# A change to a kernel

A Trainium2 kernel in raw Bass. Each change is traced through the code before it is run; then its result is given, and at the end why.

## The inputs

From the reference program:

~~~python
kernel_name = 'mk_adaln_d1_jaxref_r4_9f3fa3'
~~~

The reference program's inputs, by name, type and shape:

~~~text
L0_attn_x: float32 [1, 4096, 256]
L0_attn_mem: float32 [64, 256]
L0_attn_wq: float32 [256, 256]
L0_attn_wk: float32 [256, 256]
L0_attn_wv: float32 [256, 256]
L0_attn_wo: float32 [256, 256]
L0_attn_w1: float32 [1024, 256]
L0_attn_b1: float32 [1024]
L0_attn_w2: float32 [256, 1024]
L0_attn_b2: float32 [256]
L0_attn_lin1: float32 [256, 256]
L0_attn_lin2: float32 [256, 256]
L0_attn_alpha: float32 []
L0_attn_theta: float32 []
L0_ffn_wg: float32 [64, 256]
L0_ffn_shared_w1: float32 [1536, 256]
L0_ffn_shared_w2: float32 [256, 768]
L0_ffn_expert_w1: float32 [64, 1536, 256]
L0_ffn_expert_w2: float32 [64, 256, 768]
L0_c: float32 [1, 256]
L0_wmod: float32 [256, 1536]
~~~

## The kernel

This version passes the check below. Parts that the changes do not touch are left out, as marked.

~~~python
import math
from contextlib import ExitStack
import concourse.bass as bass
from concourse import mybir
F32 = mybir.dt.float32
F32R = mybir.dt.float32r
BF16 = mybir.dt.bfloat16
I32 = mybir.dt.int32
U32 = mybir.dt.uint32
ALU = mybir.AluOpType
ACT = mybir.ActivationFunctionType
AX = mybir.AxisListType.X
P = 128
D = 256
DC = D // P
HID = 1024
HC = HID // P
# ... lines 18 to 20 left out
TOKENS = 4096
TILES = TOKENS // P
CH = 512
TPC = CH // P
CHUNKS = TOKENS // CH
E = 64
TOPK = 8
HELD = 3
FFN = 768
FC = FFN // P
CAP = 160
CAP_B = CAP - P
HALF = CAP // 2
ROW = D + E + 1
# ... lines 35 to 39 left out
def wait_past(engine, sem, value):
    if isinstance(value, int) and value <= 0:
        return
    engine.wait_ge(sem, value)
def wait_apart(engine, sem, value, passed):
    engine.wait_ge(sem, value)
    engine.sem_inc(passed, 1)
# ... lines 47 to 66 left out
def inverse_sqrt(dve, done, calls, y, var, t):
# ... lines 68 to 76 left out
    for k, op in enumerate(ops):
        op().then_inc(done, 1)
        dve.wait_ge(done, calls * RSQRT_OPS + k + 1)
def shared_buffers(nc, ctx, inner):
    def sb(where, name, shape, dt=F32):
        return where.enter_context(nc.sbuf_tensor(name, shape, dt))
    return {
        "mod": sb(ctx, "mod", [P, 6, D]),
        "ident": sb(ctx, "ident", [P, P]),
        "early": sb(ctx, "early", [P, HC * CH]),
        "last_row": sb(ctx, "last_row", [P, TPC, ROW]),
        "last_index": sb(ctx, "last_index", [P, TPC, TOPK], U32),
        "w1T": [sb(inner, f"w1T_{part}", [P, DC, HID], F32R) for part in ("high", "low")],
        "w2T": [sb(inner, f"w2T_{part}", [P, HC, D], F32R) for part in ("high", "low")],
        "b1c": sb(inner, "b1c", [P, HC]),
        "b2c": sb(inner, "b2c", [P, DC]),
        "pair": [sb(inner, f"pair_{part}", [P, HC, P], F32R) for part in ("high", "low")],
# ... lines 94 to 96 left out
def cut(pair, *at):
    return tuple(t[at] for t in pair)
def memory_stage(nc, T, buf, psum, S):
    with ExitStack() as ctx:
        def sb(name, shape, dt=F32):
            return ctx.enter_context(nc.sbuf_tensor("a_" + name, shape, dt))
# ... lines 103 to 114 left out
        step = sb("step", [P, 1])
# ... lines 116 to 119 left out
        fill = sb("fill", [P, 2, ROW])
# ... lines 121 to 149 left out
        h = flat(buf["last_row"][:])[:, 0:HID]
        e_sum = flat(buf["last_row"][:])[:, HID:HID + D]
        gp = sb("gp", [P, HID])
        hT = buf["pair"]
# ... lines 154 to 174 left out
        LAST = TILES
        def tiles(eng, body):
            for n in range(4):
                body(n, n, n // 2)
            with eng.Fori(1, TILES // 4) as i:
                for q in range(4):
                    body(i * 4 + q, q, i * 2 + q // 2)
            body(LAST, 0, LAST // 2)
        slots = T["slots"].rearrange("(e r) d -> r e d", e=E)
        CLEARED = E // (TILES // 2)
        def known(n, least):
            return not isinstance(n, int) or n >= least
# ... lines 187 to 190 left out
        def _(sp):
# ... lines 192 to 218 left out
            def step(n, p):
                sp.wait_ge(S("xn"), n) if known(n, 1) else sp.wait_ge(S("xm"), 1)
                sp.dma_start(x_in[p][:], x_rows[bass.ds((n + 1) * P, P), :]).then_inc(S(f"x_in{p}"), 16)
                keep_xT(n)
                keep_swaT(n - 1)
# ... lines 224 to 231 left out
            def clear_slots(i):
                part = bass.ds(i * CLEARED, CLEARED)
                for half, rows in enumerate((P, CAP_B)):
                    sp.dma_start(slots[half * P:half * P + rows, part, :],
                                 fill[0:rows, half, :].unsqueeze(1).to_broadcast([rows, CLEARED, ROW]))\
                        .then_inc(S("slots_out"), 16)
            step(0, 0)
# ... lines 239 to 241 left out
            step(1, 1)
# ... lines 243 to 246 left out
            step(2, 0)
# ... lines 248 to 252 left out
            with sp.Fori(1, TILES // 2 - 1) as i:
                step(i * 2 + 1, 1)
                clear_slots(i)
                step(i * 2 + 2, 0)
# ... lines 257 to 270 left out
        def _(pool):
# ... lines 272 to 305 left out
            pool.tensor_copy(fill[:, :, D + E:ROW].bitcast(I32), slot_id[:].unsqueeze(2)).then_inc(S("fill"), 1)
# ... lines 307 to 310 left out
            def sums(m):
                pool.wait_ge(S("dz"), 2 * m + 2)
                if m is LAST:
# ... lines 314 to 316 left out
            def body(n, q, pairs):
                pool.wait_ge(S("xm_high"), n + 1)
                wait_past(pool, S("dW_mm"), 4 * n - 8)
                pool.tensor_tensor(xms[q][1][:], xm[:], xms[q][0][:].bitcast(F32), ALU.subtract)\
                    .then_inc(S("xm_low"), 1)
                if known(n, 2):
                    if not known(n, 3):
                        pool.wait_ge(S("d_zero"), 1)
                    sums(n - 2)
                pool.wait_ge(S("prec"), n + 1)
                pool.tensor_tensor(prob[:], prob[:], prec[:].unsqueeze(2).to_broadcast([P, HEADS, 2 * P]),
                                   ALU.mult).then_inc(S("prob"), 1)
                pool.wait_ge(S("sg"), n + 1)
                if known(n, 1):
                    wait_past(pool, S("hT_mm"), 2 * n)
                    wait_past(pool, S("h_low"), n)
                    pool.tensor_tensor(h[:], zb[:], sg[:], ALU.mult).then_inc(S("h"), 1)
                pool.wait_ge(S("om"), n + 1)
                pool.wait_ge(S("h"), n + 1)
                pool.tensor_tensor(om[:], h[:], om[:], ALU.mult).then_inc(S("h_om"), 1)
                pool.wait_ge(S("h_om"), n + 1)
                wait_past(pool, S("dz"), 2 * n)
                pool.tensor_tensor(gp[:], om[:], sg[:], ALU.add).then_inc(S("gp"), 1)
                if not known(n, 1):
                    weight_low(6, "w2n_low", dW2, w2n)
                pool.wait_ge(S("e"), n + 1)
                wait_past(pool, S("e_sum"), n)
                pool.tensor_tensor(e_sum[:], e_sum[:], e[:], ALU.add).then_inc(S("e_sum"), 1)
                if known(n, 1) and not known(n, 2):
                    pool.wait_ge(S("stats"), 4)
                    pool.memset(dz_sum[:], 0.0).then_inc(S("d_zero"), 1)
            tiles(pool, body)
# ... lines 349 to 351 left out
        def _(act):
# ... lines 353 to 357 left out
            def turned(n):
# ... lines 359 to 362 left out
                wait_past(act, S("z_mm"), 2 * n)
# ... lines 364 to 378 left out
            def dz_high(m, pm):
                if m is LAST:
# ... lines 381 to 386 left out
                elif not known(m, 2):
                    act.wait_ge(S("stats"), CHUNKS)
# ... lines 389 to 394 left out
            def body(n, q, pairs):
# ... lines 396 to 431 left out
                if n is not LAST:
# ... lines 433 to 441 left out
                for g in range(2):
                    act.wait_ge(S("hT_mm"), 2 * n + g + 1)
                    wait_past(act, S("pred_mm"), n)
                    act.copy(flat(hT[0][:, 4 * g:4 * g + 4, :]), bank(3 + g)).then_inc(S("hT_high"), 1)
                if n is not LAST:
# ... lines 447 to 471 left out
            tiles(act, body)
# ... lines 473 to 475 left out
            act.copy(flat(hT[0][:]), first_xT(buf)).then_inc(S("xT_first_high"), 1)
# ... lines 477 to 486 left out
        def _(dve):
# ... lines 488 to 523 left out
            def turned_low(n):
                dve.wait_ge(S("xT_high"), n + 1)
                wait_past(dve, S("z_mm"), 2 * n)
# ... lines 527 to 561 left out
            def body(n, q, pairs):
# ... lines 563 to 590 left out
                for g in range(2):
                    dve.wait_ge(S("z_mm"), 2 * n + g + 1)
# ... lines 593 to 615 left out
                if n is not LAST:
# ... lines 617 to 622 left out
                if first:
# ... lines 624 to 626 left out
                    dve.tensor_scalar(step[:], theta[:], -1.0, None, ALU.mult).then_inc(S("rates"), 1)
                for g in range(2):
# ... lines 629 to 632 left out
                    dve.tensor_tensor(flat(hT[1][:, 4 * g:4 * g + 4, :]), bank(3 + g),
                                      flat(hT[0][:, 4 * g:4 * g + 4, :]).bitcast(F32), ALU.subtract)\
# ... lines 635 to 638 left out
                if n is not LAST:
# ... lines 640 to 642 left out
                if first:
# ... lines 644 to 647 left out
                    dve.tensor_scalar(b2row[:], b2row[:], step[:, 0:1], None, ALU.mult).then_inc(S("b2row"), 1)
# ... lines 649 to 651 left out
                elif known(n, 3) and not known(n, 4):
                    deviations(1, range(1, CHUNKS))
# ... lines 654 to 657 left out
                dve.scalar_tensor_tensor(out=e[:], in0=bank(7, D), scalar=step[:, 0:1], in1=b2row[:],
# ... lines 659 to 672 left out
            tiles(dve, body)
            error_low(LAST, 0)
            dve.wait_ge(S("xT_first_high"), 1)
            dve.tensor_tensor(flat(hT[1][:]), first_xT(buf), flat(hT[0][:]).bitcast(F32), ALU.subtract)\
# ... lines 677 to 689 left out
            for b, at in ((b1c, slice(0, HC)), (b2c, slice(HC, HC + DC))):
                dve.scalar_tensor_tensor(out=b[:], in0=b[:], scalar=keep[:, 0:1], in1=psum[3][:, at],
# ... lines 692 to 695 left out
        def _(pe):
# ... lines 697 to 740 left out
            def gradient_w1(b, tiles, banks):
                pe.wait_ge(S("xm_low"), b - 1 + len(tiles))
                pe.wait_ge(S("dz_low"), 2 * (b - 1 + len(tiles)))
                for j in range(4):
                    yield j
                    for t, at in enumerate(tiles):
                        ins = mm_split(nc, bank(banks[j]),
                                       cut(xms[at], slice(None), slice((j // 2) * P, (j // 2 + 1) * P)),
                                       cut(dzs[t], slice(None), slice((j % 2) * CH, (j % 2 + 1) * CH)),
                                       t == 0, at == tiles[-1])
# ... lines 751 to 772 left out
            def hidden_layer(n, g, ks):
                for k in ks:
                    ins = mm_split(nc, bank(5 + g), cut(xTs, slice(None), k, slice(None)),
                                   cut(w1T, slice(None), k, slice(g * CH, (g + 1) * CH)), k == 0, k == DC - 1)
                if ks[-1] == DC - 1:
                    ins.then_inc(S("z_mm"), 1)
            def body(n, q, pairs):
# ... lines 780 to 838 left out
                if n is not LAST:
# ... lines 840 to 855 left out
                for k in range(HC):
# ... lines 857 to 860 left out
                    ins = mm_split(nc, bank(7, D), cut(hT, slice(None), k, slice(None)),
                                   cut(w2T, slice(None), k, slice(None)), k == 0, k == HC - 1)
# ... lines 863 to 870 left out
            tiles(pe, body)
            def last_w1(at, t, first, last):
                for j in range(4):
                    ins = mm_split(nc, bank(3 + j),
                                   cut(xms[at], slice(None), slice((j // 2) * P, (j // 2 + 1) * P)),
# ... lines 876 to 913 left out
            for j in range(HC):
                mm(psum[3][:, j:j + 1], dz_sum[:, j * P:(j + 1) * P], ones[:, 0:1], True, True)
            for j in range(DC):
                ins = mm(psum[3][:, HC + j:HC + j + 1], e_sum[:, j * P:(j + 1) * P], ones[:, 0:1], True, True)
            ins.then_inc(S("db_mm"), 1)
def token_stage(nc, T, buf, psum, S):
    with ExitStack() as ctx:
        def sb(name, shape, dt=F32):
            return ctx.enter_context(nc.sbuf_tensor("b_" + name, shape, dt))
# ... lines 923 to 928 left out
        s2T = split("s2T", [P, FC, D])
        before = sb("before", [P, P], BF16)
# ... lines 931 to 937 left out
        hidden = buf["early"][:].rearrange("p (j n) -> p j n", j=HC)
        h2 = split("h2", [P, HC, CH])
# ... lines 940 to 948 left out
        hm = sb("hm", [P, TPC, D])
        hT = sb("hT", [P, DC, CH])
        hTs = split("hT", [P, DC, CH])
# ... lines 952 to 956 left out
        top = sb("top", [P, TPC, TOPK])
        rest = sb("rest", [P, TPC, E])
        chosen = sb("chosen", [P, TPC, E])
        chosen_b = sb("chosen_b", [P, TPC, E], BF16)
        wsum = sb("wsum", [P, TPC])
        wrec = sb("wrec", [P, TPC])
        rank = sb("rank", [P, TPC, E])
# ... lines 964 to 971 stand in the diff
            return nc.tensor.matmul(out, lhsT, rhs, start=first, stop=last, skip_group_check=True)
        def wide(a, n):
            return a.unsqueeze(2).to_broadcast([P, TPC, n])
        def rows_of(a):
            return a.unsqueeze(1).to_broadcast([P, TPC, D])
        def block_of(a, k):
            return a[:, :, k * P:(k + 1) * P]
        def by_tile(a):
            return a.rearrange("p (t n) -> p t n", t=TPC)
        gT, sil, gTs = hidden, [hidden[:, FC + p, :] for p in range(2)], h2
# ... lines 982 to 988 stand in the diff
        s2_raw = hidden[:, 0:FC // 2, :].rearrange("p j n -> p (j n)")
        base = g2
        x_rows = T["x"].rearrange("(c t p) d -> p (c t) d", p=P, t=TPC)
        xT_tiles = T["xT"].rearrange("(c t p) d -> p (c t) d", p=P, t=TPC)
        swaT_tiles = T["swaT"].rearrange("(c t p) d -> p (c t) d", p=P, t=TPC)
        out_rows = T["out"][0:TOKENS, :].rearrange("(c t p) d -> p (c t) d", p=P, t=TPC)
        BANK_Z = range(8)
        BANK_FIRST = [3, 4, 5, 6] + W2T_AT
        BANK_SH = [2, 3, 4, 5, 6, 7, 0, 1, 2, 3, 4, 5]
        BANK_LAST = [3, 4, 2, 1, 7, 0, 5, 6, 3, 4, 2, 1]
# ... lines 999 to 1004 stand in the diff
            def tiles(c):
                return bass.ds(c * TPC, TPC)
            def load_xT(c):
                wait_past(sp, S("xT_low"), c - 1)
                sp.dma_start(xT[:], xT_tiles[:, tiles(c), :]).then_inc(S("xT_in"), 16)
# ... lines 1010 to 1030 left out
            with sp.Fori(1, CHUNKS - 2) as c:
                load_xT(c + 2)
                load_swaT(c + 1)
                store(c)
                load(c + 1)
            load_swaT(CHUNKS - 1)
            store(CHUNKS - 2)
            load(CHUNKS - 1)
            store(CHUNKS - 1)
# ... lines 1040 to 1046 stand in the diff
            sp.wait_ge(S("w1_first"), 16)
            sp.wait_ge(S("x_first"), 16)
        @block.gpsimd
        def _(pool):
            pool.memset(before[:], 1.0)
            pool.memset(every[:], 1.0)
            pool.memset(carry[:], 0.0).then_inc(S("set"), 1)
            pool.wait_ge(S("set"), 1)
            pool.affine_select(out=before[:], in_=before[:], compare_op=ALU.is_gt, fill=0.0, base=0,
                               pattern=[[1, P]], channel_multiplier=-1)
# ... lines 1057 to 1084 stand in the diff
        def _(act):
            def turned_rows(c, banks):
                for g in range(2):
                    act.wait_ge(S("hT_mm"), 2 * c - 1 + g)
                    act.copy(hT[:, :, g * D:(g + 1) * D],
                             bank(banks[g]).rearrange("p (k t) -> p k t", k=DC)).then_inc(S("hT"), 1)
            def late(c):
                act.wait_ge(S("hT"), 2 * c)
# ... lines 1093 to 1100 stand in the diff
                act.copy(gTs[0][:, j, :], gT[:, j, :]).then_inc(S("gT_high"), 1)
            def silu(c, banks, j):
                act.wait_ge(S("sh_mm"), (c - 1) * 2 * FC + 2 * j + 1)
                wait_past(act, S("gT"), (c - 1) * FC + max(j - 1, 0))
                act.activation(sil[j % 2], bank(banks[2 * j]), ACT.Silu).then_inc(S("sil"), 1)
            def late_shared(c, banks):
                for j in range(FC):
                    silu(c, banks, j)
                    if j > 0:
                        gT_high(c, j - 1)
                gT_high(c, FC - 1)
            def x_high(c):
# ... lines 1113 to 1119 stand in the diff
                        wait_past(act, S("so_mm"), 2 * (c - 1))
                        act.activation(hidden[:, j, :], bank((BANK_Z if after else BANK_FIRST)[j]), ACT.Silu, bias=b1c[:, j:j + 1])\
                           .then_inc(S("h2"), 1)
                    if j > 0:
                        act.wait_ge(S("h2"), c * HC + j)
                        wait_past(act, S("om_mm"), 2 * c)
                        act.copy(h2[0][:, j - 1, :], hidden[:, j - 1, :]).then_inc(S("h2_high"), 1)
                if after:
                    turned_rows(c, (0, 1))
                    late(c)
                if not after:
                    act.wait_ge(S("s1_in"), 16 * len(s1_raw))
                    for cols, raw in s1_raw:
                        act.copy(s1_flat[0][:, cols], raw).then_inc(S("s1_high"), 1)
# ... lines 1134 to 1140 stand in the diff
                        wait_past(act, S("mT_mm"), 2 * c)
                        if g == 1:
                            wait_past(act, S("base_out"), (c - 1) * 16)
                        act.activation(block_of(dst, m), by_tile(bank(banks[m])), ACT.Sigmoid)\
                           .then_inc(S("gated"), 1)
                if after and more:
                    late_shared(c, BANK_SH)
            body(0, False, True)
# ... lines 1149 to 1158 stand in the diff
            gT_high(LAST, 1)
            for j in (2, 3, 4):
                silu(LAST, BANK_LAST, j)
            gT_high(LAST, 2)
            turned_rows(CHUNKS, (7, 0))
            gT_high(LAST, 3)
            silu(LAST, BANK_LAST, 5)
            gT_high(LAST, 4)
            late(CHUNKS)
            gT_high(LAST, 5)
            act.copy(buf["last_row"][:, :, 0:D], hm_last[:]).then_inc(S("row_x"), 1)
            late_shared(CHUNKS, BANK_END)
        @block.vector
        def _(dve):
            def clamps():
                dve.tensor_scalar(mod[:, 4, :], mod[:, 4, :], 1.0, None, ALU.add)
                clamp = hm
# ... lines 1176 to 1192 left out
            def h2_low(c):
                for g in range(4):
                    dve.wait_ge(S("h2_high"), c * HC + 2 * g + 2)
# ... lines 1196 to 1198 left out
            def scores(c, at):
                lp = bank(at, TPC * E).rearrange("p (t e) -> p t e", t=TPC)
                dve.wait_ge(S("gate_mm"), c)
                dve.tensor_reduce(lmax[:], lp, AX, ALU.max).then_inc(S("lmax"), 1)
                dve.wait_ge(S("lmax"), c)
                dve.tensor_tensor(lg[:], lp, wide(lmax[:], E), ALU.subtract).then_inc(S("lg"), 1)
# ... lines 1205 to 1211 stand in the diff
                dve.reciprocal(grec[:], gsum[:]).then_inc(S("grec"), 1)
                dve.wait_ge(S("grec"), c)
                dve.tensor_tensor(gate[:], gate[:], wide(grec[:], E), ALU.mult).then_inc(S("gate"), 1)
                wait_apart(dve, S("gate"), c, S("passed_dve"))
                for t in range(TPC):
                    ins = dve.max(top[:, t, :], gate[:, t, :])
                ins.then_inc(S("top"), 1)
                wait_apart(dve, S("top"), c, S("passed_dve"))
                for t in range(TPC):
                    dve.match_replace(out=rest[:, t, :], in_to_replace=top[:, t, :], in_values=gate[:, t, :],
                                      imm_value=-1.0)
                dve.tensor_reduce(wsum[:], top[:], AX, ALU.add).then_inc(S("rest"), 1)
                dve.wait_ge(S("rest"), c)
                dve.tensor_scalar(wsum[:], wsum[:], F32_EPS, None, ALU.max)
                dve.tensor_scalar(chosen_b[:], rest[:], 0.0, None, ALU.is_lt)
                dve.tensor_scalar(chosen[:], rest[:], 0.0, None, ALU.is_lt).then_inc(S("chosen"), 1)
# ... lines 1228 to 1237 stand in the diff
                    dve.tensor_tensor(rank[:, t, :], psum[1][:, D + t * E:D + (t + 1) * E], carry[:], ALU.add)\
                       .then_inc(S("rank"), 1)
                    dve.wait_ge(S("rank"), (c - 1) * TPC + t + 1)
                    dve.tensor_tensor(carry[:], carry[:], psum[1][:, t * E:(t + 1) * E], ALU.add)\
                       .then_inc(S("carry"), 1)
                dve.scalar_tensor_tensor(out=fits[:], in0=rank[:], scalar=float(CAP), in1=chosen[:],
                                         op0=ALU.is_lt, op1=ALU.mult)
                dve.tensor_tensor(slot[:], slot_base[:].unsqueeze(1).to_broadcast([P, TPC, E]), rank[:], ALU.subtract)\
                   .then_inc(S("fits"), 1)
                dve.wait_ge(S("fits"), c)
                dve.tensor_tensor(slot[:], slot[:], fits[:], ALU.mult).then_inc(S("slot"), 1)
                wait_apart(dve, S("slot"), c, S("passed_dve"))
                for t in range(TPC):
# ... lines 1251 to 1258 stand in the diff
                dve.tensor_tensor(g1[:], g1[:], swaT[:], ALU.mult)
                dve.wait_ge(S("gated"), 4 * c + 4)
                dve.tensor_tensor(g2[:], g2[:], om[:], ALU.mult).then_inc(S("parts"), 1)
                dve.wait_ge(S("parts"), c + 1)
                dve.tensor_tensor(g1[:], g1[:], g2[:], ALU.add).then_inc(S("merged"), 1)
            def gT_low(c, j):
                dve.wait_ge(S("gT_high"), (c - 1) * FC + j + 1)
                low(gTs[1][:, j, :], gT[:, j, :], gTs[0][:, j, :]).then_inc(S("gT_low"), 1)
            def gated(c, banks, j):
                dve.wait_ge(S("sil"), (c - 1) * FC + j + 1)
                dve.wait_ge(S("sh_mm"), (c - 1) * 2 * FC + 2 * j + 2)
                wait_past(dve, S("so_mm"), (c - 1) * 2)
                dve.tensor_tensor(gT[:, j, :], bank(banks[2 * j + 1]), sil[j % 2], ALU.mult).then_inc(S("gT"), 1)
            def shared(c, banks):
                for j in range(FC):
# ... lines 1274 to 1276 left out
                gT_low(c, FC - 1)
            def base_rows(c, merges, x2, base=base):
                dve.wait_ge(S("merged"), merges)
                for g in range(2):
                    dve.wait_ge(S("so_mm"), 2 * c - 1 + g)
                    if not isinstance(c, int) or c < CHUNKS:
# ... lines 1283 to 1289 left out
            def residual(c, x2, hm, last):
# ... lines 1291 to 1312 left out
                    wait_past(dve, S("row_x"), c)
                for t in range(TPC):
                    ins = dve.tensor_scalar(hm[:, t, :], x2[:, t, :], moments[:, t, 0:1], rstd[:, t:t + 1],
                                            ALU.subtract, ALU.mult)
                ins.then_inc(S("hn"), 1)
                dve.wait_ge(S("hn"), c + 1)
# ... lines 1319 to 1330 stand in the diff
                        low(s1_flat[1][:, cols], raw, s1_flat[0][:, cols]).then_inc(S("s1_low"), 1)
                    x_low(c + 1)
                for m in range(DC):
                    dve.wait_ge(S("om_mm"), 2 * c + m + 1)
                    wait_past(dve, S("parts"), c)
# ... lines 1336 to 1342 stand in the diff
                if not after:
                    dve.wait_ge(S("s2_high"), 1)
                    low(flat(s2T[1][:]), s2_raw, flat(s2T[0][:])).then_inc(S("s2_low"), 1)
                if more:
                    if after:
                        x_low(c + 1)
                        base_rows(c, c + 1, x2)
                    residual(c, x2, hm, False)
                else:
                    for j in (0, 1):
                        gated(c, BANK_LAST, j)
                    residual(c, x2_last, hm_last, True)
            for g in range(4):
                low(flat(w2T[1][:, 2 * g:2 * g + 2, :]), bank(W2T_AT[g]), flat(w2T[0][:, 2 * g:2 * g + 2, :]))\
# ... lines 1357 to 1366 stand in the diff
            gT_low(LAST, 3)
            scores(CHUNKS, 5)
            gated(LAST, BANK_LAST, 5)
            gT_low(LAST, 4)
            hT_low(CHUNKS)
            gT_low(LAST, 5)
            route(CHUNKS, buf["last_row"])
            slots_of(CHUNKS, buf["last_index"])
            base_rows(CHUNKS - 1, CHUNKS, x2)
            shared(CHUNKS, BANK_END)
            base_rows(CHUNKS, CHUNKS, x2_last, last_base(buf))
        @block.tensor
        def _(pe):
            def turn(out, src):
                return nc.tensor.transpose(out, src, ident[:])
            def turn_rows(c, hm, banks=(0, 1)):
                pe.wait_ge(S("hm"), c)
                for g in range(2):
                    for b in range(4):
                        k, t = b // 2, 2 * g + b % 2
                        ins = turn(psum[banks[g]][:, b * P:(b + 1) * P], hm[:, t, k * P:(k + 1) * P])
                    ins.then_inc(S("hT_mm"), 1)
            def gates(c, at=2):
                pe.wait_ge(S("hT"), 2 * c)
                for t in range(TPC):
                    for k in range(DC):
                        ins = mm(psum[at][:, t * E:(t + 1) * E], hT[:, k, t * P:(t + 1) * P], wgT[:, k, :],
# ... lines 1394 to 1400 left out
            def shared_up(c, banks, step, blocks=range(2 * FC)):
                for i in blocks:
                    j, part = i // 2, i % 2
                    step(i)
                    if i >= 8:
                        pe.wait_ge(S("gT"), (c - 1) * FC + (i - 8) // 2 + 1)
                    col = (FC + j if part == 0 else j) * P
# ... lines 1408 to 1410 left out
                    ins.then_inc(S("sh_mm"), 1)
            def shared_down(c, order=((0, 0, range(FC)), (0, 1, range(FC)), (1, 0, range(FC)), (1, 1, range(FC)))):
                seen = -1
                for g, t, ks in order:
                    for k in ks:
                        if k > seen:
                            pe.wait_ge(S("gT_low"), (c - 1) * FC + max(k, 2) + 1)
                            seen = k
                        ins = mm_split(nc, psum[6 + g][:, t * D:(t + 1) * D],
                                       cut(gTs, slice(None), k, slice((2 * g + t) * P, (2 * g + t + 1) * P)),
                                       cut(s2T, slice(None), k, slice(None)), k == 0, k == FC - 1)
                    if t == 1:
                        ins.then_inc(S("so_mm"), 1)
# ... lines 1424 to 1455 left out
            def gate_of_attention(c, m):
                for k in range(DC):
                    ins = mm(bank(5 + m), linT[:, 0, k, m * P:(m + 1) * P], block_of(swaT, k), k == 0, k == DC - 1)
                ins.then_inc(S("lin_mm"), 1)
            def body(c, after, last=False):
                if after:
                    pe.wait_ge(S("xT_low"), c)
                for j in range(HC):
                    if not after and j >= 4:
# ... lines 1465 to 1467 left out
                    if j == 6 and after:
                        wait_past(pe, S("base_raw"), 2 * c - 2)
                    for k in range(DC):
                        ins = mm_split(nc, bank((BANK_Z if after else BANK_FIRST)[j]), cut(w1T, slice(None), k, slice(j * P, (j + 1) * P)),
                                       [block_of(a, k) for a in xTs], k == 0, k == DC - 1)
                    ins.then_inc(S("z_mm"), 1)
                if not after:
                    pe.wait_ge(S("lin_in"), 16)
                pe.wait_ge(S("swaT_in"), 16 * (c + 1))
                pe.wait_ge(S("h2"), c * HC + 6)
                gate_of_attention(c, 0)
                if after:
                    turn_rows(c, hm)
                pe.wait_ge(S("h2"), c * HC + 7)
                gate_of_attention(c, 1)
                if after:
                    gates(c)
                pe.wait_ge(S("h2"), c * HC + 5)
                for m in range(DC):
                    for k in range(HC):
                        if m == 0 and k % 2 == 0:
                            pe.wait_ge(S("h2_low"), c * 4 + k // 2 + 1)
                        ins = mm_split(nc, bank(3 + m), cut(w2T, slice(None), k, slice(m * P, (m + 1) * P)),
                                       cut(h2, slice(None), k, slice(None)), k == 0, k == HC - 1)
                    ins.then_inc(S("om_mm"), 1)
                if after:
                    ranks(c)
                for k in range(DC):
                    pe.wait_ge(S("om"), 2 * c + k + 1)
                    for m in range(DC):
                        ins = mm(bank((7, 0)[m]), linT[:, 1, k, m * P:(m + 1) * P], block_of(om, k), k == 0, k == DC - 1)
                        if k == DC - 1:
                            ins.then_inc(S("lin_mm"), 1)
                if after and not last:
# ... lines 1502 to 1511 left out
                if last:
                    shared_up(c, BANK_LAST, lambda i: after_merge(c, i), range(4, 2 * FC))
            body(0, False)
# ... lines 1515 to 1517 left out
            body(1, True)
            with pe.Fori(2, CHUNKS - 1) as c:
                body(c, True)
            body(LAST, True, last=True)
            pe.wait_ge(S("gT"), (LAST - 1) * FC + 3)
            turn_rows(CHUNKS, hm_last, (7, 0))
            pe.wait_ge(S("gT"), (LAST - 1) * FC + 4)
            gates(CHUNKS, 5)
            shared_down(LAST, ((0, 0, range(4)), (1, 0, range(4)), (0, 0, range(4, FC)), (1, 0, range(4, FC)),
                               (0, 1, range(FC)), (1, 1, range(FC))))
            shared_up(CHUNKS, BANK_END, lambda i: at_end(CHUNKS, i))
            shared_down(CHUNKS)
def first_rows(buf):
    return flat(buf["mod"][0:HALF, 0:3, :])[:, 0:2 * ROW].rearrange("p (h d) -> p h d", h=2)
# ... lines 1532 to 1535 left out
def scatter_rows(pool, T, row, index, ks, last_slot, done):
    for k in ks:
        for t in range(TPC):
            pool.indirect_dma_start(
                out=T["slots"], out_offset=bass.IndirectOffsetOnAxis(ap=index[:, t, k:k + 1], axis=0),
                in_=row[:, t, :], in_offset=None, bounds_check=last_slot, oob_is_err=False).then_inc(done(k), 16)
def expert_stage(nc, T, buf, psum, S):
    with ExitStack() as ctx:
        def sb(name, shape, dt=F32):
            return ctx.enter_context(nc.sbuf_tensor("c_" + name, shape, dt))
        mod, ident = buf["mod"], buf["ident"]
        w1 = [buf["early"][:, 0:DC * 2 * FFN].rearrange("p (k f) -> p k f", k=DC), sb("w1_1", [P, DC, 2 * FFN])]
        w2 = [sb(f"w2_{p}", [P, FC, D]) for p in range(2)]
        x = [first_rows(buf)] + [sb(f"x{q}", [HALF, 2, ROW])[:] for q in range(1, 4)]
        xT = [sb(f"xT{p}", [P, DC, CAP]) for p in range(2)]
        sil = sb("sil", [P, FC, CAP])
        gT = [sb(f"gT{p}", [P, FC, CAP]) for p in range(2)]
        yT = sb("yT", [P, DC, CAP])
        y = sb("y", [HALF, 2, D])
        H = FC // 2
# ... lines 1556 to 1558 left out
        def experts(eng, step, between=None):
            for n in range(4):
                step(n, n, 1, n // 2 + 1)
            if between:
                between()
            with eng.Fori(1, E // 4) as i:
                for q in range(4):
                    step(i * 4 + q, q, i + 1, i * 2 + q // 2 + 1)
        block = ctx.enter_context(nc.Block())
        @block.sync
        def _(sp):
# ... lines 1570 to 1573 left out
            def step(n, q, rows_in, weights_in):
                p = q % 2
                wait_past(sp, S("added"), (n - 3) * 32)
                if isinstance(n, int) and n >= HELD:
                    sp.wait_ge(S(f"level{n}"), 16 * TPC)
                if not isinstance(n, int) or n >= 1:
                    sp.dma_start(x[q], slot_rows(T, n)).then_inc(S(f"x_in{q}"), 16)
                    load_w2(n - 1, 1 - p)
                    wait_past(sp, S("h_mm"), (n - 1) * 4)
                    sp.dma_start(w1[p][:], T["e1T"][bass.ds(n, 1)].rearrange("a p k f -> p (a k) f"))\
                      .then_inc(S(f"w1_in{p}"), 16)
            def listed():
                for k in range(4, TOPK):
# ... lines 1587 to 1589 left out
            experts(sp, step, listed)
            load_w2(E - 1, 1)
        @block.scalar
        def _(act):
# ... lines 1594 to 1599 left out
            def step(n, q, rows_in, weights_in):
                p = q % 2
                act.wait_ge(S("xT_mm"), n + 1)
                wait_past(act, S("h_mm"), (n - 1) * 4)
                act.copy(flat(xT[p][:]), psum[0][:, 0:DC * CAP]).then_inc(S("xT"), 1)
                if not isinstance(n, int) or n >= 1:
                    y_cols(n - 1)
                for g in range(2):
                    act.wait_ge(S("h_mm"), 4 * n + 2 * g + 1)
                    wait_past(act, S("gT"), 2 * n - 1 + g)
                    act.activation(flat(sil[:, g * H:(g + 1) * H, :]), psum[1 + 2 * g][:, 0:H * CAP], ACT.Silu)\
                       .then_inc(S("sil"), 1)
            experts(act, step)
            y_cols(E - 1)
        @block.vector
        def _(dve):
# ... lines 1616 to 1623 left out
            def step(n, q, rows_in, weights_in):
                p = q % 2
                for g in range(2):
                    dve.wait_ge(S("sil"), 2 * n + g + 1)
                    dve.wait_ge(S("h_mm"), 4 * n + 2 * g + 2)
                    wait_past(dve, S("y_mm"), n - 1)
                    dve.tensor_tensor(flat(gT[p][:, g * H:(g + 1) * H, :]), psum[2 + 2 * g][:, 0:H * CAP],
                                      flat(sil[:, g * H:(g + 1) * H, :]), ALU.mult).then_inc(S("gT"), 1)
                if not isinstance(n, int) or n >= 1:
                    y_rows(n - 1, (q - 1) % 4)
            experts(dve, step)
            y_rows(E - 1, 3)
        @block.gpsimd
        def _(pool):
            last_row = pool.to_reg(TOKENS + CAP - 1)
            def step(n, q, rows_in, weights_in):
                wait_past(pool, S("added"), n * 32)
                wait_apart(pool, S("y"), n + 1, S("passed_pool"))
                for h in range(2):
                    token = x[q][:, h, D + E:ROW].bitcast(U32)
                    pool.indirect_dma_start(
                        out=T["out"], out_offset=bass.IndirectOffsetOnAxis(ap=token, axis=0),
                        in_=y[:, h, :], in_offset=None, bounds_check=last_row, oob_is_err=True,
                        compute_op=ALU.add).then_inc(S("added"), 16)
            last_slot = pool.to_reg(E * CAP - 1)
            scatter_rows(pool, T, buf["last_row"], buf["last_index"], range(HELD, TOPK), last_slot,
                         lambda k: S(f"level{k}"))
            pool.wait_ge(S("base_out"), 16)
            experts(pool, step)
            pool.wait_ge(S("added"), E * 32)
        @block.tensor
        def _(pe):
# ... lines 1656 to 1663 left out
            def up(n, p, weights_in):
                wait_past(pe, S(f"w1_in{p}"), (weights_in - (1 - p)) * 16)
                pe.wait_ge(S("xT"), n + 1)
                for g in range(2):
                    for part in range(2):
                        wait_past(pe, S("sil" if part == 0 else "gT"), 2 * n - 1 + g)
                        for j in range(H):
                            col = ((FC if part == 0 else 0) + g * H + j) * P
# ... lines 1672 to 1675 left out
            def down(n, p, weights_in):
                pe.wait_ge(S(f"w2_in{p}"), weights_in * 16)
                wait_past(pe, S("yT"), n)
                for g in range(2):
                    pe.wait_ge(S("gT"), 2 * n + g + 1)
                    for m in range(DC):
                        for k in range(g * H, (g + 1) * H):
                            ins = mm(psum[Y_BANK[m]][:, 0:CAP], w2[p][:, k, m * P:(m + 1) * P], gT[p][:, k, :],
                                     k == 0, k == FC - 1)
# ... lines 1685 to 1693 left out
            def step(n, q, rows_in, weights_in):
                p = q % 2
                late = not isinstance(n, int) or n >= 1
                turn_x(n, q, rows_in)
                if late:
                    down(n - 1, 1 - p, weights_in - (1 - p))
                up(n, p, weights_in)
                if late:
                    turn_y(n - 1)
            experts(pe, step)
# ... lines 1704 to 1717 left out
def kernel(**inputs):
# ... lines 1719 to 1727 left out
    arrays = {
# ... lines 1729 to 1738 left out
        "b1c": np.ascontiguousarray(w["attn_b1"].reshape(HC, P).T),
# ... lines 1740 to 1747 left out
        "e2T": np.ascontiguousarray(e2.reshape(E, D, FC, P).transpose(0, 3, 2, 1)),
# ... lines 1749 to 1752 left out
    T = {k: nc.dram_tensor("in_" + k, v.shape, mybir.dt.from_np(v.dtype), kind="ExternalInput").ap()
         for k, v in arrays.items()}
# ... lines 1755 to 1757 left out
    T["slots"] = nc.dram_tensor("slots", (E * CAP, ROW), F32, kind="Internal").ap()
# ... lines 1759 to 1761 left out
~~~

## The check

Each version is built for the chip and then run in the instruction-level simulator with its race detector on. The run must end, and the outputs must be finite and agree with the reference within bounds. A version can fail by a data race, a semaphore race, a deadlock, NaN or inf, wrong values, a read of memory that it has not written, or a refusal by the build. The simulator fills memory that was never written with NaN and refuses most reads of bytes that still belong to an earlier tile.

## Change 1, to the kernel above

~~~diff
--- before.py
+++ after.py
@@ -964,8 +964,8 @@
         fits = sb("fits", [P, TPC, E])
         slot = sb("slot", [P, TPC, E])
         slot8 = sb("slot8", [P, TPC, TOPK])
-        index = sb("index", [P, TPC, TOPK], U32)
-        row = sb("row", [P, TPC, ROW])
+        index = [sb(f"index{p}", [P, TPC, TOPK], U32) for p in range(2)]
+        row = [sb(f"row{p}", [P, TPC, ROW]) for p in range(2)]
         def bank(b, n=CH):
             return psum[b][:, 0:n]
         def mm(out, lhsT, rhs, first, last):
@@ -982,7 +982,7 @@
         x2_last, hm_last = xT, swaT
         s1_flat = [flat(t[:]) for t in s1T]
         s1_raw, at = [], 0
-        for t in (row, buf["last_row"], hT):
+        for t in (row[0], buf["last_row"], hT):
             n = min(math.prod(t.shape[1:]), DC * 2 * FFN - at)
             s1_raw.append((slice(at, at + n), flat(t[:])[:, 0:n]))
             at += n
@@ -999,6 +999,8 @@
         BANK_END = [2, 3, 4, 5, 0, 1, 6, 7, 2, 3, 4, 5]
         LAST = CHUNKS - 1
         LIST = 16 * TPC * TOPK
+        def sent(c, p):
+            return (c - 2 + p) * (LIST // 2)
         block = ctx.enter_context(nc.Block())
         @block.sync
         def _(sp):
@@ -1040,7 +1042,8 @@
             sp.wait_ge(S("gT_low"), CHUNKS * FC)
             sp.dma_start(buf["early"][:, 0:DC * 2 * FFN], T["e1T"][0].rearrange("p k f -> p (k f)"))\
               .then_inc(S("w1_first"), 16)
-            sp.wait_ge(S("row_out"), (CHUNKS - 1) * LIST)
+            for p in range(2):
+                sp.wait_ge(S(f"row_out{p}"), sent(CHUNKS + p, p))
             sp.wait_ge(S("level0"), 16 * TPC)
             sp.dma_start(first_rows(buf), slot_rows(T, 0)).then_inc(S("x_first"), 16)
             sp.wait_ge(S("base_out"), 16 * (CHUNKS - 1))
@@ -1057,28 +1060,42 @@
             pool.iota(slot_base[:], pattern=[[-CAP, E]], base=E * CAP, channel_multiplier=0,
                       allow_small_or_imprecise_dtypes=True)
             pool.iota(token[:], pattern=[[P, TPC]], base=0, channel_multiplier=1).then_inc(S("route_const"), 1)
-            def tokens(c, row):
-                if not isinstance(c, int) or c > 1:
-                    wait_apart(pool, S("row_out"), (c - 1) * LIST, S("passed_pool"))
+            def tokens(c, row, p=None):
+                if p is not None and (not isinstance(c, int) or c > 2):
+                    wait_apart(pool, S(f"row_out{p}"), sent(c, p), S("passed_pool"))
                 pool.tensor_copy(row[:, :, D + E:ROW].bitcast(I32), token[:].unsqueeze(2)).then_inc(S("row_id"), 1)
                 wait_apart(pool, S("row_id"), c, S("passed_pool"))
                 pool.tensor_scalar(token[:], token[:], float(CH), None, ALU.add).then_inc(S("token"), 1)
                 wait_apart(pool, S("token"), c, S("passed_pool"))
-            def scatter(c, row, index, ks, done):
+            def pace(c, k):
+                at = (None, ("sh_mm", (c - 1) * 2 * FC + 9), ("sh_mm", c * 2 * FC), ("so_mm", 2 * c),
+                      ("z_mm", (c + 1) * HC + 5), ("lin_mm", (c + 1) * 4 + 1), ("om_mm", (c + 1) * 2 + 1),
+                      ("om_mm", (c + 1) * 2 + 2))[k]
+                if at:
+                    wait_apart(pool, S(at[0]), at[1], S("passed_pool"))
+            def scatter(c, row, index, ks, done, step=None):
                 wait_apart(pool, S("weight"), c, S("passed_pool"))
                 wait_apart(pool, S("row_x"), c, S("passed_pool"))
                 wait_apart(pool, S("index"), c, S("passed_pool"))
-                scatter_rows(pool, T, row, index, ks, last_slot, done)
+                for k in ks:
+                    if step:
+                        step(c, k)
+                    scatter_rows(pool, T, row, index, (k,), last_slot, done)
             last_slot = pool.to_reg(E * CAP - 1)
             pool.wait_ge(S("s1_low"), len(s1_raw))
-            tokens(1, row)
-            scatter(1, row, index, range(TOPK), lambda k: S("row_out"))
-            with pool.Fori(2, CHUNKS) as c:
-                tokens(c, row)
-                scatter(c, row, index, range(TOPK), lambda k: S("row_out"))
+            def routed_chunk(c, p, step):
+                tokens(c, row[p], p)
+                scatter(c, row[p], index[p], range(TOPK), lambda k: S(f"row_out{p}"), step)
+            routed_chunk(1, 1, pace)
+            routed_chunk(2, 0, pace)
+            with pool.Fori(3, LAST, 2) as c:
+                routed_chunk(c, 1, pace)
+                routed_chunk(c + 1, 0, pace)
+            routed_chunk(LAST, 1, None)
             tokens(CHUNKS, buf["last_row"])
             scatter(CHUNKS, buf["last_row"], buf["last_index"], range(HELD), lambda k: S(f"level{k}"))
-            pool.wait_ge(S("row_out"), (CHUNKS - 1) * LIST)
+            for p in range(2):
+                pool.wait_ge(S(f"row_out{p}"), sent(CHUNKS + p, p))
             for k in range(HELD):
                 pool.wait_ge(S(f"level{k}"), 16 * TPC)
         @block.scalar
@@ -1093,8 +1110,8 @@
                 act.copy(flat(hTs[0][:]), flat(hT[:])).then_inc(S("hT_high"), 1)
                 act.wait_ge(S("lg"), c)
                 act.activation(gate[:], lg[:], ACT.Exp).then_inc(S("gate_exp"), 1)
-            def copy_rows(c, hm, row):
-                wait_past(act, S("row_out"), (c - 1) * LIST)
+            def copy_rows(c, hm, row, p):
+                wait_past(act, S(f"row_out{p}"), sent(c, p))
                 act.copy(row[:, :, 0:D], hm[:]).then_inc(S("row_x"), 1)
             def gT_high(c, j):
                 act.wait_ge(S("gT"), (c - 1) * FC + j + 1)
@@ -1113,7 +1130,7 @@
                 act.wait_ge(S("xT_in"), 16 * c)
                 wait_past(act, S("z_mm"), c * HC)
                 act.copy(xTs[0][:], xT[:]).then_inc(S("xT_high"), 1)
-            def body(c, after, more):
+            def body(c, after, more, p=None):
                 for j in range(HC + 1):
                     if j < HC:
                         act.wait_ge(S("z_mm"), c * HC + j + 1)
@@ -1134,7 +1151,7 @@
                 if more:
                     x_high(c + 1)
                 if after:
-                    copy_rows(c, hm, row)
+                    copy_rows(c, hm, row[p], p)
                 for g, (dst, banks) in enumerate(((g1, (5, 6)), (g2, (7, 0)))):
                     for m in range(DC):
                         act.wait_ge(S("lin_mm"), c * 4 + 2 * g + m + 1)
@@ -1149,10 +1166,12 @@
             act.wait_ge(S("s2_in"), 16)
             act.copy(flat(s2T[0][:]), s2_raw).then_inc(S("s2_high"), 1)
             act.wait_ge(S("s2_low"), 1)
-            body(1, True, True)
-            with act.Fori(2, CHUNKS - 1) as c:
-                body(c, True, True)
-            body(LAST, True, False)
+            body(1, True, True, 1)
+            body(2, True, True, 0)
+            with act.Fori(3, LAST, 2) as c:
+                body(c, True, True, 1)
+                body(c + 1, True, True, 0)
+            body(LAST, True, False, 1)
             silu(LAST, BANK_LAST, 0)
             silu(LAST, BANK_LAST, 1)
             gT_high(LAST, 0)
@@ -1205,7 +1224,7 @@
             def hT_low(c):
                 dve.wait_ge(S("hT_high"), c)
                 low(flat(hTs[1][:]), flat(hT[:]), flat(hTs[0][:])).then_inc(S("hT_low"), 1)
-            def route(c, row):
+            def route(c, row, p=None):
                 dve.wait_ge(S("gate_exp"), c)
                 dve.tensor_reduce(gsum[:], gate[:], AX, ALU.add).then_inc(S("gsum"), 1)
                 dve.wait_ge(S("gsum"), c)
@@ -1228,10 +1247,10 @@
                 dve.wait_ge(S("chosen"), c)
                 dve.reciprocal(wrec[:], wsum[:]).then_inc(S("wrec"), 1)
                 dve.wait_ge(S("wrec"), c)
-                if row is not buf["last_row"]:
-                    wait_past(dve, S("row_out"), (c - 1) * LIST)
+                if p is not None:
+                    wait_past(dve, S(f"row_out{p}"), sent(c, p))
                 dve.tensor_tensor(row[:, :, D:D + E], gate[:], wide(wrec[:], E), ALU.mult).then_inc(S("weight"), 1)
-            def slots_of(c, index):
+            def slots_of(c, index, p=None):
                 dve.wait_ge(S("rank_mm"), c)
                 for t in range(TPC):
                     wait_past(dve, S("carry"), (c - 1) * TPC + t)
@@ -1251,8 +1270,8 @@
                     ins = dve.max(slot8[:, t, :], slot[:, t, :])
                 ins.then_inc(S("slot8"), 1)
                 dve.wait_ge(S("slot8"), c)
-                if index is not buf["last_index"]:
-                    wait_past(dve, S("row_out"), (c - 1) * LIST)
+                if p is not None:
+                    wait_past(dve, S(f"row_out{p}"), sent(c, p))
                 dve.tensor_scalar(index[:], slot8[:], -1.0, float(E * CAP), ALU.mult, ALU.add).then_inc(S("index"), 1)
             def merge(c):
                 dve.wait_ge(S("gated"), 4 * c + 2)
@@ -1319,12 +1338,12 @@
                 dve.tensor_tensor(hm[:], hm[:], rows_of(mod[:, 4, :]), ALU.mult).then_inc(S("hscaled"), 1)
                 dve.wait_ge(S("hscaled"), c + 1)
                 dve.tensor_tensor(hm[:], hm[:], rows_of(mod[:, 3, :]), ALU.add).then_inc(S("hm"), 1)
-            def body(c, after, more):
+            def body(c, after, more, p=None):
                 h2_low(c)
                 if after:
                     scores(c, 2)
                     hT_low(c)
-                    route(c, row)
+                    route(c, row[p], p)
                 else:
                     for i, (cols, raw) in enumerate(s1_raw):
                         dve.wait_ge(S("s1_high"), i + 1)
@@ -1336,7 +1355,7 @@
                     dve.tensor_scalar(block_of(om, m), by_tile(bank(3 + m)), b2c[:, m:m + 1], None, ALU.add)\
                        .then_inc(S("om"), 1)
                 if after:
-                    slots_of(c, index)
+                    slots_of(c, index[p], p)
                 if after and more:
                     shared(c, BANK_SH)
                 merge(c)
@@ -1357,10 +1376,12 @@
                     .then_inc(S("w2T_low"), 1)
             clamps()
             body(0, False, True)
-            body(1, True, True)
-            with dve.Fori(2, CHUNKS - 1) as c:
-                body(c, True, True)
-            body(LAST, True, False)
+            body(1, True, True, 1)
+            body(2, True, True, 0)
+            with dve.Fori(3, LAST, 2) as c:
+                body(c, True, True, 1)
+                body(c + 1, True, True, 0)
+            body(LAST, True, False, 1)
             for j in (2, 3, 4):
                 gated(LAST, BANK_LAST, j)
                 gT_low(LAST, j - 2)
~~~

### Trace

1. The diff in order:
 - `index` and `row` become lists of two ([P,4,8] U32 and [P,4,321] F32 each).
 - `s1_raw` stages through `row[0]`.
 - `sent(c, p)` is new. The semaphore `row_out` becomes `row_out0` and `row_out1`.
 - sp's end wait covers both new semaphores.
 - pool: `tokens` takes `p`; `pace` is new (waits on `sh_mm`, `so_mm`, `z_mm`, `lin_mm`, `om_mm`); `scatter` runs per k; chunks 1 and 2 are peeled, followed by `Fori(3, LAST, 2)`, then LAST.
 - act: `copy_rows` and `body` take `p`, with the same peeling.
 - dve: `route`, `slots_of` and `body` take `p`, with the same peeling.

2. Counts. CH = 512 and TPC = 4, so CHUNKS = 8, LAST = 7 and LIST = 16·4·8 = 512. Each chunk's 32 scatters add 512 to one semaphore. `sent(c, p)` is `(c - 2 + p) * 256`.
 - Odd buffer, p = 1: c = 1 gives 0, c = 3 gives 512, c = 5 gives 1024, c = 7 gives 1536. The odd chunks before them number 0, 1, 2 and 3, which agrees.
 - Even buffer, p = 0: c = 2 gives 0, c = 4 gives 512, c = 6 gives 1024. This agrees with 0, 1 and 2 earlier chunks.
 - At the end, `sent(8, 0)` = 1536 is three even chunks (2, 4, 6), and `sent(9, 1)` = 2048 is four odd ones.

3. Loop cover. `Fori(3, LAST, 2)` with bound 7 yields c = 3 and 5, and the pair bodies run 3, 4, 5, 6. With 1, 2 and LAST outside, every chunk from 1 to 7 runs once on pool, act and dve. Parity matches: odd chunks take p = 1 and even ones p = 0, on all three engines. PE keeps `Fori(2, CHUNKS - 1)`, which is 2 to 6. The engines' loops already had different bounds (sp 1..5, pool 2..7), and only semaphores join them.

4. Can a writer touch `row[p]` or `index[p]` while an older scatter still reads it?
 - act at c = 3: `wait_past(act, S(f"row_out{p}"), sent(c, p))` asks row_out1 ≥ 512, the full count of chunk 1's 32 DMAs.
 - dve asks the same before writing the D:D+E columns and before writing `index[p]`.
 - pool asks the same in `tokens` when c > 2.
 - For c = 1 and 2 there is no earlier scatter from that buffer, so skipping is right.

 The Trainium skill's DMA page says that only the full increment shows all data landed, and that two DMAs sharing a semaphore can fill one another's partial count. Here chunk 3's scatters start only after pool itself has passed 512, so no later increment can stand in for an earlier one. The three waiters of chunk c also pass before pool's `weight`, `row_x` and `index` waits let chunk c's scatter begin.

5. Startup use of `row[0]`. It holds raw weights that act and dve read in body 0. Pool's first write follows `pool.wait_ge(S("s1_low"), len(s1_raw))`. dve's own write comes at chunk 2, after body 0 in its stream and after `s1_low` consumers further on. Could act's `copy_rows(2, ...)`, whose wait value is 0, overtake dve's `low` reads? `act.wait_ge(S("s2_low"), 1)` comes before body 1 on act, and dve issues the `s2_low` operation after the `s1_low` ones. More strongly, act's `turned_rows(2, ...)` needs `hT_mm`, which needs `hm` from a residual that dve finishes later, after semaphore round trips. That chain holds off the write. `row[1]` has no staging use, so chunk 1 is freer than before.

6. Is every column of `row[1]` written before chunk 1's scatter reads it? Columns 0:D come from `copy_rows(1, hm, row[1], 1)`, D:D+E from `route(1, row[1], 1)` and the last from `tokens(1, row[1], 1)`. `index[1]` comes from `slots_of(1, index[1], 1)`. `scatter` waits for `weight`, `row_x` and `index` at c, and `tokens` for `row_id`. All four parts are covered.

7. `tokens(CHUNKS, buf["last_row"])` no longer waits for earlier scatters. What did that wait protect? `last_row` is read by no chunk 1–7 scatter. `token` is read and advanced only by pool, with `row_id` and `token` waits at c. The staged weights in `last_row` are covered by `s1_low`.

8. Scatters of consecutive chunks may now be in flight together on `T["slots"]`. Can two write one row? Ranks add `carry`, which grows by the chunk's counts through the `rank`/`carry` chain, so every kept (expert, token) pair has its own slot. Rejected ones have index E·CAP, above `last_slot` = E·CAP − 1, and are dropped by the bounds check. Within one chunk the 32 scatters were already unordered on disjoint rows. sp's `slot_rows(T, 0)` read still follows both full counts and `level0`.

9. Can `pace` ask for a count never reached? It is used for c = 1 to 6; at c = 6:
 - `sh_mm` 5·12+9 = 69, then 72; chunk 6 ends at 72.
 - `so_mm` 12: two per chunk, so 12 after chunk 6.
 - `z_mm` 7·8+5 = 61 of 64.
 - `lin_mm` 29 of 32, four per body.
 - `om_mm` 15 and 16 of 16.

 LAST passes None, so nothing past body 7 is asked for.

10. Can `pace` form a cycle? Scatter(c) ends after `om_mm` 2(c+1)+2, inside PE body c+1. Its dependants include act `copy_rows(c + 2)` and dve `route(c + 2)` and `slots_of(c + 2)`, all in body c+2. PE reaching `om_mm` in body c+1 needs `h2_low(c+1)`, `hT` and `gT`. In body c+1, dve's waits on row buffers concern chunk c−1, whose last pace is `om_mm` 2c+2, in body c.

 Middle trip, c = 4: scatter(4) needs om_mm 12 from body 5. dve's `route(5)` waits row_out1 ≥ 1024, chunks 1 and 3, and chunk 3's last pace is om_mm 10, from body 4. The chain runs strictly backwards. With one buffer, act and dve in body c+1 would have waited for chunk c itself; two buffers remove that.

11. Does the wait order inside one scatter fit PE's order? PE's body issues z, the attention gates, om, the later `lin_mm`, then the shared part. `pace` goes sh, sh, so (body c), then z +5, lin +1, om +1, om +2 (body c+1), which is the same order. Lines 1502 to 1511, which place the shared calls in body c, are left out; base_rows' `so_mm` 2c−1+g agrees with two per chunk. These semaphores are cumulative and raised by PE, and an extra reader does not disturb other waiters.

12. Names and build. `S(f"row_out{p}")` follows the form of `S(f"x_in{p}")`; how S makes semaphores is left out. The lambda binds `p` as the argument of `routed_chunk`. `row[0]` is a tensor and has `.shape` and `[:]`. `if at` tests a tuple or None. Loop expressions such as `c + 1` resemble `i * 4 + q` elsewhere. No operand changes its engine.

13. Space grows by 5136 + 128 = 5264 bytes per partition. A full sum cannot be formed, since many token-stage tensors are in left-out lines, and the reuse of buffers suggests a fairly full SBUF. No printed line shows an overflow.

14. Weighing. Parities, counts and loop bounds agree, no wait cycle appears, and every reuse has a full-count wait. The riskiest new access is act's write of `row[p]` two chunks later; `wait_past(act, S(f"row_out{p}"), sent(c, p))` closes it. The remaining doubts are space and unseen builder limits. The version is expected to pass.

Verdict before the run: it passes the check (chance of passing: 80 in 100).

### Result

The version passed the check. It also gave the right result on a Trainium2 chip.

## Why change 1 passed

A near version failed with a semaphore race:

~~~text
SemaphoreRace: Activation (I-4673) waits for semaphore $115 b_row_out >= 512, which can be met by Pool (I-3963) (incremented it to 16), Pool (I-3964) (incremented it to 32), Pool (I-3965) (incremented it to 48), Pool (I-3966) (incremented it to 64), Pool (I-3969) (incremented it to 80), Pool (I-3970) (incremented it to 96), Pool (I-3971) (incremented it to 112), Pool (I-3972) (incremented it to 128), Pool (I-3975) (incremented it to 144), Pool (I-3976) (incremented it to 160), Pool (I-3977) (incremented it to 176), Pool (I-3978) (incremented it to 192), Pool (I-3981) (incremented it to 208), Pool (I-3982) (incremented it to 224), Pool (I-3983) (incremented it to 240), Pool (I-3984) (incremen [cut]
~~~

From that version to this one (the hunks that bear on the fault; 8 others are left out):

~~~diff
--- before.py
+++ after.py
@@ -1000,4 +1000,6 @@
         LAST = CHUNKS - 1
         LIST = 16 * TPC * TOPK
+        def sent(c, p):
+            return (c - 2 + p) * (LIST // 2)
         block = ctx.enter_context(nc.Block())
         @block.sync
@@ -1058,7 +1061,7 @@
                       allow_small_or_imprecise_dtypes=True)
             pool.iota(token[:], pattern=[[P, TPC]], base=0, channel_multiplier=1).then_inc(S("route_const"), 1)
-            def tokens(c, row):
-                if not isinstance(c, int) or c > 2:
-                    wait_apart(pool, S("row_out"), (c - 2) * LIST, S("passed_pool"))
+            def tokens(c, row, p=None):
+                if p is not None and (not isinstance(c, int) or c > 2):
+                    wait_apart(pool, S(f"row_out{p}"), sent(c, p), S("passed_pool"))
                 pool.tensor_copy(row[:, :, D + E:ROW].bitcast(I32), token[:].unsqueeze(2)).then_inc(S("row_id"), 1)
                 wait_apart(pool, S("row_id"), c, S("passed_pool"))
@@ -1082,6 +1085,6 @@
             pool.wait_ge(S("s1_low"), len(s1_raw))
             def routed_chunk(c, p, step):
-                tokens(c, row[p])
-                scatter(c, row[p], index[p], range(TOPK), lambda k: S("row_out"), step)
+                tokens(c, row[p], p)
+                scatter(c, row[p], index[p], range(TOPK), lambda k: S(f"row_out{p}"), step)
             routed_chunk(1, 1, pace)
             routed_chunk(2, 0, pace)
@@ -1107,6 +1111,6 @@
                 act.wait_ge(S("lg"), c)
                 act.activation(gate[:], lg[:], ACT.Exp).then_inc(S("gate_exp"), 1)
-            def copy_rows(c, hm, row):
-                wait_past(act, S("row_out"), (c - 2) * LIST)
+            def copy_rows(c, hm, row, p):
+                wait_past(act, S(f"row_out{p}"), sent(c, p))
                 act.copy(row[:, :, 0:D], hm[:]).then_inc(S("row_x"), 1)
             def gT_high(c, j):
~~~

The place most easily broken is the wait that frees a row buffer while the other chunk's scatters are in flight. Two buffers let chunk 2's scatters start before chunk 1's have all landed.

The near version counted both chunks on one `row_out`, and `copy_rows` waited for `(c - 2) * LIST`. The message's `b_row_out >= 512` fits c = 3 there: it stands for "chunk 1 is done". But chunk 2 raises the same semaphore, so some of its increments can fill the count while a chunk 1 scatter still reads `row[1]`. The printed part of the message is cut at its early increments, so which Pool instructions belong to chunk 2 is likely rather than shown.

The passing version splits the count with `lambda k: S(f"row_out{p}")` and waits for `sent(c, p)`. For c = 3 that is 512 on `row_out1`, exactly chunk 1's 32 scatters of 16. Chunk 3 raises `row_out1` next, and its scatters first wait for `row_x`, which Activation raises after its own wait.

The deciding rule is in the Trainium skill's DMA page: in-flight DMAs sharing a semaphore can fill each other's partial count, so where a wait is for only part of what is in flight on it, each in-flight slot needs its own. The message agrees. The original single-buffer kernel kept one semaphore safe by waiting for `(c - 1) * LIST`, every scatter issued so far.

The trace in hindsight. Step 4 decided it: chunk 3's scatters start only after the 512 on `row_out1` has been passed, and the three waiters of a chunk pass before its scatter begins. Steps 2 and 9 recount correctly: 1536 and 2048 at the end, and at c = 6 the `pace` targets 69, 72, 12, 61, 29, 15 and 16 are all reached. Step 10's backward chain holds, with `om_mm` 10 in body 4. Step 11 rested partly on left-out lines for the place of the shared calls. Step 13 left the space total open, though its growth of 5264 bytes is right. The pass settles the build and space doubt, and for this run the ordering in left-out code; the chip run also gave the right result.

To carry over. When a buffer filled for DMA is doubled so that two chunks' transfers can be in flight, check that each buffer's completions have their own semaphore, and that each later increment of it is ordered after every waiter for the earlier count has passed, or after the increments which that count takes in.
